# A change to a kernel

A Trainium2 kernel in raw Bass. Each change is traced through the code before it is run; then its result is given, and at the end why.

## The inputs

From the reference program:

~~~python
kernel_name = 'mk_gnn_resnorm_d2_gnn_r32_b1bfe8'
~~~

The reference program's inputs, by name, type and shape:

~~~text
x: float32 [3125, 16]
src: int32 [100000]
dst: int32 [100000]
edge_attr_16: float32 [100000, 16]
L0_gnn_W_msg: float32 [16, 256]
L0_gnn_b_msg: float32 [256]
L0_gnn_W_attn: float32 [16, 256]
L0_gnn_b_attn: float32 [256]
L1_gnn_eps1: float32 []
L1_gnn_w1a: float32 [16, 16]
L1_gnn_b1a: float32 [16]
L1_gnn_w1b: float32 [16, 16]
L1_gnn_b1b: float32 [16]
L1_gnn_eps2: float32 []
L1_gnn_w2a: float32 [16, 16]
L1_gnn_b2a: float32 [16]
L1_gnn_w2b: float32 [16, 16]
L1_gnn_b2b: float32 [16]
~~~

## The kernel

This version passes the check below. Parts that the changes do not touch are left out, as marked.

~~~python
from contextlib import ExitStack
import concourse.bass as bass
from concourse import mybir
F32 = mybir.dt.float32
BF16 = mybir.dt.bfloat16
FP16 = mybir.dt.float16
I32 = mybir.dt.int32
ALU = mybir.AluOpType
ACT = mybir.ActivationFunctionType
AX = mybir.AxisListType
P = 128
N = 3125
E = 100000
F = 16
C = F * F
NT = -(-N // P)
NP = NT * P
G = 8
GROUPS = (E + N * (G - 1)) // G
T = -(-GROUPS // (3 * P)) * 3
S = T * P
ROW = 102
KROWS = 100
SR = 256
SROWS = -(-E // SR)
STEPS = -(-(T + NT) // 4) * 4
WIN = 20
NW = NP // WIN
WG = 16
CW = WIN * NT
EU = 3
UNITS = -(-E // (EU * P))
ET = UNITS * EU
LOOPS = ((E // G) // (3 * P) + 1, T // 3)
JOINS = ((E // G // P + NT + 3) // 4, STEPS // 4)
CH = 3 * P
BIG = 1.0e30
FAR = 3.0e38
FLAG = N
PREP = 8
PP = 125
PC = E // PP // PREP
EPS = 1e-5
EXACT = 256
BLOCKS = [(n0, min(512, NP - n0)) for n0 in range(0, NP, 512)]
NB = len(BLOCKS)
assert GROUPS <= S and PP * PC * PREP == E and NW % WG == 0 and NW * WIN == NP
def ge(eng, sema, value):
    if not isinstance(value, int) or value > 0:
        eng.wait_ge(sema, value)
def program(nc, x, src, dst, ef, w_msg, b_msg, w_att, b_att, gin, out):
    with ExitStack() as ctx:
        def sem(name):
            return ctx.enter_context(nc.semaphore(name))
        def sb(name, shape, dt, at=ctx):
            return at.enter_context(nc.sbuf_tensor(name, shape, dt))
        def dram(name, shape, dt):
            return nc.dram_tensor(name, shape, dt).ap()
        edge_rows = dram("edge_rows", (E + G, ROW), BF16)
        x_table = dram("x_table", (FLAG + N, F), F32)
        dst_rows = dram("dst_rows", (SROWS, SR), I32)
        start_row_d = dram("start_row_d", (NP + 8,), F32)
        g0_row_d = dram("g0_row_d", (NP,), F32)
# ... lines 64 to 70 left out
        bank = [ctx.enter_context(nc.psum_tensor(f"bank{i}", [P, 512], F32)) for i in range(8)]
        turned = bank[4][:, :].bitcast(BF16)
        identf = sb("identf", [P, P], F32)
        identb = sb("identb", [P, P], BF16)
        iotaf = sb("iotaf", [P, P], F32)
        iota_key = sb("iota_key", [P, CW], FP16)
        iota_lo = sb("iota_lo", [P, P], FP16)
        ones_row = sb("ones_row", [1, P], F32)
        w500 = sb("w500", [P, NW], F32)
        wst = sb("wst", [KROWS, 2 * C], BF16)
# ... lines 81 to 84 left out
        win_unit = sb("win_unit", [1, NW + 1], I32)
        kb = sb("kb", [P, ET], F32)
        lo = sb("lo", [P, ET], BF16)
        setup = ExitStack()
        r_a = sb("r_a", [1, NP + 8], F32, setup)
        r_b = sb("r_b", [1, NP], F32, setup)
        r_c = sb("r_c", [1, NP], F32, setup)
        r_g = sb("r_g", [1, NP], F32, setup)
        r_i = sb("r_i", [1, NP], I32, setup)
        ef_in = sb("ef_in", [PP, 2, PC, F], F32, setup)
        resid = sb("resid", [PP, PC, F], F32, setup)
        rows = sb("rows", [PP, 2, PC, ROW], BF16, setup)
        src_i = sb("src_i", [PP, PREP, PC], I32, setup)
        node_id = sb("node_id", [P, NT], F32, setup)
        pads = sb("pads", [P, 512], F32, setup)
        ones_t = sb("ones_t", [PP, N * F // PP], F32, setup)
        pad_end = sb("pad_end", [1, 8], F32, setup)
        pads_i = sb("pads_i", [1, SR], I32, setup)
        found_r = sb("found_r", [P, NT], F32, setup)
# ... lines 104 to 126 left out
        gm = sb("gm", [P, 4, T], F32, tables)
        gid = sb("gid", [P, T], F32, tables)
        estf = sb("estf", [P, T], F32, tables)
        eslot = sb("eslot", [P, T, G], F32, tables)
        wf = sb("wf", [F + 1, 2 * C], F32, tables)
        wh = sb("wh", [F + 1, 3, 2 * C], BF16, tables)
        wflag = sb("wflag", [1, 2 * C], BF16, tables)
# ... lines 134 to 147 left out
        level1 = ExitStack()
        blk = sb("blk", [P, 3, G, ROW], BF16, level1)
        eft = sb("eft", [KROWS, 3, G, P], BF16, level1)
        hb = sb("hb", [P, 3, G, F], F32, level1)
        em = sb("em", [P, 3, G, 2, C], F32, level1)
        mx = sb("mx", [P, 2, C], F32, level1)
        spb = sb("spb", [P, 3, 3 * C], F32, level1)
        estc = sb("estc", [P, 3], I32, level1)
        idxi = sb("idxi", [P, 3, G], I32, level1)
        est_i = sb("est_i", [P, T + 1], I32, level1)
        empty = sb("empty", [P, T * G], I32, level1)
        level1.close()
        scans = ExitStack()
        fence = sb("fence", [P, S + 1], BF16, scans)
# ... lines 162 to 177 left out
        ginx = ExitStack()
# ... lines 179 to 201 left out
        extra = sb("extra", [3 * F, 512], F32, ginx)
        hn = sb("hn", [P, NT, F], F32, ginx)
        hn2 = sb("hn2", [P, NT, F], F32, ginx)
        ginx.close()
        (
            const_ready, pool_step, dve_step, in_x, in_last, in_src, pad_out, last_ready, last_bcast,
            rows_found, search_in, start_ready, start_turned, start_kept, start_out, row_in, row_ready,
            row_out, nm_in, nm_turned, scatter_ready, scattered, table_in, carry_ready, carry_turned,
            carry_scanned, carry_back, owner_ready, owner_out, owner_in, fence_ready, fence_out,
# ... lines 211 to 215 left out
            hot_used, win_ps, win_ev, gin_in, xs_ready, conv_ps, conv_ev, xt_ps, xt_ev, hid_ps, hid_ev, map2,
            lsm_e, lsm_s, lsm_l, y_ready, out_done, zero_ready, x_zero, lo_ready, sq_done, acc_zero,
            tile_hot_ready, step_owners, left_ready, left_or, left_out, left_past, any_ready, any_turned,
            flag_ready, zeros_out, left_in, left_ps, left_kept, sums_out, extra_in, agg_ready
        ) = [sem(n) for n in (
            "const_ready pool_step dve_step in_x in_last in_src pad_out last_ready last_bcast rows_found "
            "search_in start_ready start_turned start_kept start_out row_in row_ready row_out nm_in nm_turned "
            "scatter_ready scattered table_in carry_ready carry_turned carry_scanned carry_back owner_ready "
            "owner_out owner_in fence_ready fence_out owners_turned tables_ready w_in w_split w_out wk_ready "
# ... lines 225 to 228 left out
            "win_ps win_ev gin_in xs_ready conv_ps conv_ev xt_ps xt_ev hid_ps hid_ev map2 lsm_e lsm_s lsm_l "
            "y_ready out_done zero_ready x_zero lo_ready sq_done acc_zero tile_hot_ready step_owners left_ready "
            "left_or left_out left_past any_ready any_turned flag_ready zeros_out left_in left_ps left_kept "
            "sums_out extra_in agg_ready").split()]
        ef_ld = [sem(f"ef_ld{i}") for i in range(2)]
        rows_out = [sem(f"rows_out{i}") for i in range(2)]
        blk_in = [sem(f"blk_in{i}") for i in range(3)]
        h_in = [sem(f"h_in{i}") for i in range(3)]
        spill_out = [sem(f"spill_out{i}") for i in range(3)]
        md_in = [sem(f"md_in{i}") for i in range(4)]
        def loops(eng):
            return eng.value_load(counts[0:1, 0:1], min_val=LOOPS[0] - 3, max_val=LOOPS[1] - 3) + 3
        def joins(eng):
            return eng.value_load(counts[0:1, 1:2], min_val=JOINS[0] - 3, max_val=JOINS[1] - 3) + 3
        def dense_windows(eng):
            return eng.value_load(counts[0:1, 2:3], min_val=0, max_val=NW - 1) + 1
        def window_units(engine, v):
            return nc.values_load_multi_w_load_instructions(win_unit[0:1, bass.ds(WG * v, WG + 1)], [engine], min_val=0,
                                                            max_val=UNITS - 1)[1]
        block = ctx.enter_context(nc.Block())
        @block.sync
        def _(sp):
# ... lines 251 to 255 left out
            sp.dma_start(dst_rows[0:SROWS - 1, :], dst[0:(SROWS - 1) * SR].rearrange("(r c) -> r c", c=SR)).then_inc(pad_out, 16)
            sp.dma_start(dst_rows[SROWS - 1:SROWS, 0:last], dst[(SROWS - 1) * SR:E].rearrange("(a c) -> a c", a=1)).then_inc(pad_out, 16)
            sp.dma_start(dst_rows[SROWS - 1:SROWS, last:SR], pads_i[0:1, 0:SR - last]).then_inc(pad_out, 16)
            sp.dma_start(x_table[0:N, :], x).then_inc(x_out, 16)
            sp.dma_start(x_table[FLAG:FLAG + N, :].rearrange("(p r) f -> p (r f)", p=PP), ones_t[:, :]).then_inc(x_out, 16)
            sp.dma_start(group_table.rearrange("(t p) k -> t (p k)", p=P), pads[0:T, 0:4 * P]).then_inc(x_out, 16)
            sp.dma_start(edge_rows[E:E + G, :].rearrange("(a e) r -> a (e r)", a=1),
                         pads[0:1, 0:G * ROW // 2].bitcast(BF16)).then_inc(x_out, 16)
            sp.wait_ge(start_kept, 1)
            sp.dma_start(start_row_d[0:NP].rearrange("(t p) -> t p", p=P), start_t[:, :]).then_inc(start_out, 16)
            sp.dma_start(start_row_d[NP:NP + 8].rearrange("(a p) -> a p", a=1), pad_end[0:1, :]).then_inc(start_out, 16)
            sp.wait_ge(start_out, 32)
            sp.dma_start(r_a[0:1, :], start_row_d.rearrange("(a p) -> a p", a=1)).then_inc(row_in, 16)
            sp.dma_start(r_b[0:1, :], start_row_d[1:NP + 1].rearrange("(a p) -> a p", a=1)).then_inc(row_in, 16)
            sp.wait_ge(row_ready, 1)
            sp.dma_start(g0_row_d.rearrange("(a p) -> a p", a=1), r_g[0:1, :]).then_inc(row_out, 16)
            sp.dma_start(slot_row_d.rearrange("(a p) -> a p", a=1), r_c[0:1, :]).then_inc(row_out, 16)
            sp.wait_ge(row_out, 32)
            sp.dma_start(nm4[:, 0, :], g0_row_d.rearrange("(t p) -> t p", p=P)).then_inc(nm_in, 16)
            sp.dma_start(nm4[:, 1, :], slot_row_d.rearrange("(t p) -> t p", p=P)).then_inc(nm_in, 16)
            sp.dma_start(nm4[:, 2, :], start_row_d[1:NP + 1].rearrange("(t p) -> t p", p=P)).then_inc(nm_in, 16)
            sp.dma_start(nm4[:, 3, :], start_row_d[0:NP].rearrange("(t p) -> t p", p=P)).then_inc(nm_in, 16)
            sp.wait_ge(scattered, 16 * NT)
            sp.dma_start(gt[:, :, :], group_table.rearrange("(t p) k -> t p k", p=P)).then_inc(table_in, 16)
            sp.wait_ge(owner_ready, 1)
            sp.dma_start(owner_d[1:S + 1].rearrange("(t p) -> t p", p=P), gs[:, 0, :]).then_inc(owner_out, 16)
            sp.dma_start(owner_d[0:1].rearrange("(a p) -> a p", a=1), minus_1[0:1, 0:1]).then_inc(owner_out, 16)
            sp.wait_ge(owner_out, 32)
            sp.dma_start(own_p[:, :], owner_d[0:S].rearrange("(t p) -> t p", p=P)).then_inc(owner_in, 16)
            sp.wait_ge(fence_ready, 1)
            sp.dma_start(fence_d[0:S].rearrange("(t p) -> t p", p=P), fence_r[:, :]).then_inc(fence_out, 16)
            sp.dma_start(fence_d[S:S + 1].rearrange("(a p) -> a p", a=1), fence_end[0:1, 0:1]).then_inc(fence_out, 16)
            def spill(t, b):
                sp.wait_ge(sums_kept, t + 1)
                sp.dma_start(group_sums[bass.ds(t, 1)].rearrange("a p c -> p (a c)"), spb[:, b, :]).then_inc(spill_out[b], 16)
            for t in range(3):
                spill(t, t)
            n3 = loops(sp)
            with sp.Fori(1, n3) as i:
                for b in range(3):
                    spill(3 * i + b, b)
            for b in range(3):
                sp.wait_ge(spill_out[b], 16 * n3)
            sp.wait_ge(fence_out, 32)
            sp.dma_start(fence[:, :], fence_d.rearrange("(a p) -> a p", a=1).to_broadcast([P, S + 1])).then_inc(fence_in, 16)
            sp.wait_ge(scans_ready, 1)
            def load(k, b):
                ge(sp, node_ps, k - 3)
                sp.nop(nofuse=True)
                tile = sp.value_load(step_tile[0:1, bass.ds(k, 1)], min_val=0, max_val=T - 1)
                sp.dma_start(md[:, b, :], group_sums[bass.ds(tile, 1)].rearrange("a p c -> p (a c)")).then_inc(md_in[b], 16)
# ... lines 307 to 354 left out
        def _(pool):
            done = [0]
            def link(ins):
                done[0] += 1
                ins.then_inc(pool_step, 1)
                pool.wait_ge(pool_step, done[0])
            def iota(t, pattern, channel=0):
                link(pool.iota(t, pattern, base=0, channel_multiplier=channel, allow_small_or_imprecise_dtypes=True))
            link(pool.memset(pads[:, :], 0.0))
            link(pool.memset(pad_end[:, :], float(E)))
            link(pool.memset(pads_i[:, :], 2 * NP))
            link(pool.memset(rl_i[:, :], 2 * NP))
            link(pool.memset(ones_row[:, :], 1.0))
            link(pool.memset(ones_t[:, :], 1.0))
            iota(iotaf[:, :], [[1, P]])
            iota(iota_key[:, :], [[1, CW]])
            iota(iota_lo[:, :], [[1, P]])
            iota(node_id[:, :], [[P, NT]], 1)
            iota(w500[:, :], [[CW, NW]])
            for m in (identf, identb):
# ... lines 375 to 377 left out
            pool.sem_inc(const_ready, 4)
            pool.memset(rows[:, :, :, 96:99], 1.0).then_inc(pre_fill, 1)
            pool.memset(rows[:, :, :, 99:100], 0.0).then_inc(pre_fill, 1)
            pool.wait_ge(rows_found, 1)
            pool.wait_ge(pad_out, 48)
            for t in range(NT):
                pool.indirect_dma_start(srow[:, t, :], None, dst_rows,
                                        bass.IndirectOffsetOnAxis(ap=found_i[:, t:t + 1], axis=0)).then_inc(search_in, 16)
            pool.wait_ge(row_ready, 1)
            iota(gid[:, :], [[P, T]], 1)
            iota(eslot[:, :, :], [[0, T], [1, G]])
            iota(kst[:, :], [[1, STEPS]])
            link(pool.memset(wflag[:, 0:C], -BIG / FLAG))
            link(pool.memset(wflag[:, C:2 * C], 0.0))
            link(pool.memset(fence_end[:, :], -BIG))
            link(pool.memset(minus_1[:, :], -1.0))
            link(pool.memset(er[:, 0, :, :], 0))
            link(pool.memset(er[:, 1, :, :], -4 * NP))
            pool.sem_inc(fill_ready, 3)
            pool.wait_ge(scatter_ready, 1)
            pool.wait_ge(x_out, 64)
            for t in range(NT):
                pool.indirect_dma_start(group_table, bass.IndirectOffsetOnAxis(ap=slot_i[:, t:t + 1], axis=0),
                                        pay[:, t, :], None, bounds_check=S - 1, oob_is_err=False).then_inc(scattered, 16)
            pool.wait_ge(tables_ready, 1)
            base = done[0]
            def fetch(t, b):
                ge(pool, rows_turned, t - 2)
                pool.nop(nofuse=True)
                pool.tensor_copy(estc[:, b:b + 1], est_i[:, bass.ds(t, 1)]).then_inc(pool_step, 1)
                pool.wait_ge(pool_step, base + 1 if isinstance(t, int) and t == 0 else base + 2 * t)
                pool.nop(nofuse=True)
                pool.indirect_dma_start(blk[:, b, :, :].rearrange("p g r -> p (g r)"), None, edge_rows,
                                        bass.IndirectOffsetOnAxis(ap=estc[:, b:b + 1], axis=0)).then_inc(blk_in[b], 16)
            def gather(t, b, i):
                pool.wait_ge(blk_in[b], 16 * (i + 1))
                ge(pool, h_in[b], 16 * G * i)
                ge(pool, slot_scored, G * (t - 2))
                pool.nop(nofuse=True)
                srcs = blk[:, b, :, :].rearrange("p g r -> p (g r)").bitcast(I32)\
                    .rearrange("p (g r) -> p g r", g=G)[:, :, KROWS // 2]
                pool.tensor_tensor(idxi[:, b, :], srcs, empty[:, bass.ds(t * G, G)], ALU.add).then_inc(pool_step, 1)
                pool.wait_ge(pool_step, base + 2 * t + 3)
                pool.nop(nofuse=True)
                for j in range(G):
                    pool.indirect_dma_start(hb[:, b, j, :], None, x_table,
                                            bass.IndirectOffsetOnAxis(ap=idxi[:, b, j:j + 1], axis=0)).then_inc(h_in[b], 16)
            n3 = loops(pool)
            n4 = joins(pool)
            fetch(0, 0)
            for t in range(3):
                fetch(t + 1, (t + 1) % 3)
                gather(t, t, 0)
            with pool.Fori(1, n3) as i:
                for b in range(3):
                    fetch(3 * i + b + 1, (b + 1) % 3)
                    gather(3 * i + b, b, i)
            pool.wait_ge(blk_in[0], 16 * n3 + 16)
            pool.nop(nofuse=True)
            pool.wait_ge(fence_in, 16)
            past = -(-(S + 1) * 2 // (8 * C)) + 1
            pool.memset(acc[:, past:NT + 1, :], 0.0).then_inc(acc_zero, 1)
            pool.wait_ge(scans_ready, 1)
            pool.memset(acc[:, 2:past, :], 0.0).then_inc(acc_zero, 1)
            pool.wait_ge(mc_done, 4 * n4)
            pool.nop(nofuse=True)
            pool.memset(x_sb[:, :, :], 0.0).then_inc(x_zero, 1)
        @block.tensor
        def _(pe):
            pe.wait_ge(const_ready, 4)
            pe.wait_ge(last_ready, 1)
# ... lines 449 to 476 left out
            def turn(t, b):
                pe.wait_ge(flag_done, t + 1)
                ge(pe, eft_done, t)
                for j in range(G):
                    mm = pe.transpose(turned[0:KROWS, j * P:(j + 1) * P], blk[:, b, j, 0:KROWS], identb[:, :])
                mm.then_inc(rows_turned, 1)
            def message(t, b, j):
                if j == 0:
                    pe.wait_ge(eft_done, t + 1)
                ge(pe, slot_scored, G * t + j - 3)
                pe.matmul(bank[j % 4][:, :], eft[:, b, j, :], wst[:, :], start=True, stop=True).then_inc(slot_product, 1)
# ... lines 488 to 502 left out
            def step(t, b, before=3, left=3):
                def totals(*slots):
                    for j in slots:
                        if before >= 2:
                            total(t - 2, (b + 1) % 3, j)
                totals(0, 1, 2)
                if before >= 1:
                    turn_max(t - 1, (b + 2) % 3)
                totals(3)
                for j in (4, 5):
                    message(t, b, j)
                totals(4)
                for j in (6, 7):
                    message(t, b, j)
                totals(5)
                if left >= 2:
                    turn(t + 2, (b + 2) % 3)
                totals(6)
                for j in range(4):
                    if left >= 1:
                        message(t + 1, (b + 1) % 3, j)
                totals(7)
# ... lines 525 to 547 left out
            def to_nodes(k, b):
                pe.wait_ge(wmul_done, k + 1)
                ge(pe, node_add, k - 3)
                pe.matmul(bank[4 + b][:, :], own_hot[:, b, :], md[:, b, C:3 * C], start=True, stop=True).then_inc(node_ps, 1)
            def join(k, b, more=True):
                if more:
                    turn_back(k + 2, (b + 2) % 4)
                to_nodes(k, b)
# ... lines 556 to 635 left out
        def _(act):
            ef_v = ef.rearrange("(p c e) f -> p c (e f)", p=PP, c=PREP)
            rows_v = edge_rows[0:E, :].rearrange("(p c e) r -> p c (e r)", p=PP, c=PREP)
            act.dma_start(src_i[:, :, :], src.rearrange("(p c e) -> p c e", p=PP, c=PREP)).then_inc(in_src, 16)
            for c in range(2):
                act.dma_start(ef_in[:, c, :, :].rearrange("p e f -> p (e f)"), ef_v[:, c]).then_inc(ef_ld[c], 16)
            act.wait_ge(pre_fill, 2)
            def raise_rows(c):
                b = c % 2
                act.wait_ge(ef_ld[b], 16 * (c // 2 + 1))
                ge(act, rows_out[b], 16 * (c // 2))
                act.activation(rows[:, b, :, 0:3 * F].rearrange("p e (k f) -> p e k f", k=3),
                               ef_in[:, b, :, :].unsqueeze(2).to_broadcast([PP, PC, 3, F]), ACT.Copy).then_inc(rows_high, 1)
                act.wait_ge(rows_resid, c + 1)
                act.activation(rows[:, b, :, 3 * F:5 * F].rearrange("p e (k f) -> p e k f", k=2),
                               resid[:, :, :].unsqueeze(2).to_broadcast([PP, PC, 2, F]), ACT.Copy).then_inc(rows_mid, 1)
                if c + 2 < PREP:
                    act.wait_ge(rows_high, c + 1)
                    act.dma_start(ef_in[:, b, :, :].rearrange("p e f -> p (e f)"), ef_v[:, c + 2]).then_inc(ef_ld[b], 16)
                act.wait_ge(rows_done, 2 * (c + 1))
                act.dma_start(rows_v[:, c], rows[:, b, :, :].rearrange("p e r -> p (e r)")).then_inc(rows_out[b], 16)
            for c in range(5):
                raise_rows(c)
# ... lines 659 to 678 left out
            def flags(t, b, i):
                act.wait_ge(blk_in[b], 16 * (i + 1))
                act.nop(nofuse=True)
                act.activation(blk[:, b, :, KROWS - 1], empty[:, bass.ds(t * G, G)], ACT.Copy).then_inc(flag_done, 1)
            def keep_turned(t, b):
                act.wait_ge(rows_turned, t + 1)
                ge(act, slot_product, G * (t - 2))
                act.activation(eft[:, b, :, :].rearrange("p g e -> p (g e)"), turned[0:KROWS, :], ACT.Copy).then_inc(eft_done, 1)
            def exps(t, b):
                for q in range(2):
                    act.wait_ge(shifted, 2 * t + q + 1)
                    act.activation(em[:, b, 4 * q:4 * q + 4, 0, :], em[:, b, 4 * q:4 * q + 4, 0, :], ACT.Exp).then_inc(exp_done, 1)
            def keep_max(t, b):
                act.wait_ge(max_turned, t + 1)
                act.nop(nofuse=True)
                act.activation(mt[:, :, bass.ds(t * P, P)], bank[6][:, 0:2 * P].rearrange("p (h g) -> p h g", h=2),
                               ACT.Copy).then_inc(max_kept, 1)
            def keep_sums(t, b, i):
                act.wait_ge(sum_done, t + 1)
                ge(act, spill_out[b], 16 * i)
                act.activation(spb[:, b, C:3 * C], bank[5][:, :], ACT.Copy).then_inc(sums_kept, 1)
            def step(t, b, i, before=3, left=3):
                if left >= 2:
                    keep_turned(t + 2, (b + 2) % 3)
                if before >= 1:
                    keep_max(t - 1, (b + 2) % 3)
                if before >= 2:
                    keep_sums(t - 2, (b + 1) % 3, i - 1 if b < 2 else i)
                exps(t, b)
                if left >= 3:
                    flags(t + 3, b, i + 1)
# ... lines 710 to 732 left out
            def factors(k, b):
                act.wait_ge(sub_done, k + 1)
                act.activation(md[:, b, 0:C], md[:, b, 0:C], ACT.Exp).then_inc(wexp_done, 1)
# ... lines 736 to 747 left out
            act.wait_ge(ln_var, 1)
            act.activation(st2[:, :], st1[:, :], ACT.Sqrt).then_inc(ln_sd, 1)
            act.wait_ge(zero_ready, 1)
            act.sem_inc(lo_ready, 1)
            def keep_counts(w, b):
                act.wait_ge(win_ps, w + 1)
                act.nop(nofuse=True)
                act.activation(cnt[:, :, bass.ds(w * WIN, WIN)],
                               bank[b][:, 0:CW].rearrange("p (n h) -> p h n", h=NT), ACT.Copy).then_inc(win_ev, 1)
# ... lines 757 to 796 left out
        def _(dve):
            done = [0]
            def link(ins):
                done[0] += 1
                ins.then_inc(dve_step, 1)
                dve.wait_ge(dve_step, done[0])
# ... lines 803 to 811 left out
            link(dve.tensor_tensor(less[:, :, 3 * fold:4 * fold], less[:, :, 0:fold], less[:, :, fold:2 * fold], ALU.add))
            link(dve.tensor_reduce(found_r[:, :], less[:, :, 3 * fold:SROWS], AX.X, ALU.add))
            dve.tensor_copy(found_i[:, :], found_r[:, :]).then_inc(rows_found, 1)
            dve.wait_ge(in_src, 16)
            def split_rows(c):
                b = c % 2
                dve.wait_ge(rows_high, c + 1)
                ge(dve, rows_mid, c)
                ge(dve, rows_done, 2 * c)
                dve.tensor_tensor(resid[:, :, :], ef_in[:, b, :, :], rows[:, b, :, 0:F], ALU.subtract).then_inc(rows_resid, 1)
                dve.tensor_copy(rows[:, b, :, :].rearrange("p e r -> p (e r)").bitcast(I32)
                                .rearrange("p (e r) -> p e r", e=PC)[:, :, KROWS // 2], src_i[:, c, :]).then_inc(rows_done, 1)
                dve.wait_ge(rows_mid, c + 1)
                dve.tensor_tensor(rows[:, b, :, 5 * F:6 * F], resid[:, :, :], rows[:, b, :, 3 * F:4 * F],
                                  ALU.subtract).then_inc(rows_done, 1)
# ... lines 827 to 925 left out
            link(dve.memset(est_i[:, T:T + 1], 0))
            link(dve.tensor_scalar(est_i[:, 0:T], estf[:, :], float(E), None, ALU.min))
            link(dve.tensor_tensor(eslot[:, :, :], eslot[:, :, :], estf[:, :].unsqueeze(2).to_broadcast([P, T, G]), ALU.add))
            link(dve.tensor_tensor(eslot[:, :, :], eslot[:, :, :], gm[:, 2, :].unsqueeze(2).to_broadcast([P, T, G]), ALU.is_ge))
            link(dve.tensor_scalar(empty[:, :], eslot[:, :, :].rearrange("p t g -> p (t g)"), float(FLAG), None, ALU.mult))
            dve.wait_ge(step_owners, 1)
            link(dve.tensor_copy(step_own[:, :], bank[6][:, 0:STEPS]))
            link(dve.tensor_tensor(step_own[:, :], bank[6][:, 2 * STEPS:3 * STEPS], step_own[:, :], ALU.subtract))
# ... lines 934 to 949 left out
            def score(t, b, j):
                dve.wait_ge(slot_product, G * t + j + 1)
                dve.tensor_tensor(em[:, b, j, :, :].rearrange("p a (i o) -> p a i o", i=F),
                                  bank[j % 4][:, :].rearrange("p (a i o) -> p a i o", a=2, i=F),
                                  hb[:, b, j, :].unsqueeze(1).unsqueeze(3).to_broadcast([P, 2, F, F]),
                                  ALU.mult).then_inc(slot_scored, 1)
            def weigh(t, b, q):
                dve.wait_ge(exp_done, 2 * t + q + 1)
                dve.tensor_tensor(em[:, b, 4 * q:4 * q + 4, 1, :], em[:, b, 4 * q:4 * q + 4, 1, :],
                                  em[:, b, 4 * q:4 * q + 4, 0, :], ALU.mult).then_inc(weighed, 1)
            def step(t, b, i, before=3):
                dve.wait_ge(h_in[b], 16 * G * (i + 1))
                ge(dve, sum_done, t - 2)
                for j in range(5):
                    score(t, b, j)
                dve.wait_ge(slot_scored, G * t + 4)
                dve.tensor_tensor(mx[:, :, :], em[:, b, 0:2, 0, :], em[:, b, 2:4, 0, :], ALU.max).then_inc(max_taken, 1)
                for q in range(2):
                    for j in ((5, 6), (7,))[q]:
                        score(t, b, j)
                    if q == 1 and before >= 1:
                        weigh(t - 1, (b + 2) % 3, 0)
                    dve.wait_ge(slot_scored, G * t + 6 + 2 * q)
                    dve.wait_ge(max_taken, 4 * t + q + 1)
                    dve.tensor_tensor(mx[:, :, :], mx[:, :, :], em[:, b, 4 + 2 * q:6 + 2 * q, 0, :], ALU.max).then_inc(max_taken, 1)
                if before >= 1:
                    weigh(t - 1, (b + 2) % 3, 1)
                dve.wait_ge(max_taken, 4 * t + 3)
                ge(dve, max_turned, t - 2)
                ge(dve, spill_out[b], 16 * i)
                dve.tensor_tensor(spb[:, b, 0:C], mx[:, 0, :], mx[:, 1, :], ALU.max).then_inc(max_taken, 1)
                dve.wait_ge(max_taken, 4 * t + 4)
                for q in range(2):
                    dve.tensor_tensor(em[:, b, 4 * q:4 * q + 4, 0, :], em[:, b, 4 * q:4 * q + 4, 0, :],
                                      spb[:, b, 0:C].unsqueeze(1).to_broadcast([P, 4, C]), ALU.subtract).then_inc(shifted, 1)
# ... lines 985 to 1017 left out
            def scale(k, b):
                dve.wait_ge(wexp_done, k + 1)
                dve.wait_ge(own_done, k + 1)
                sums = md[:, b, C:3 * C].rearrange("p (a c) -> p a c", a=2)
                dve.tensor_tensor(sums, sums, md[:, b, 0:C].unsqueeze(1).to_broadcast([P, 2, C]), ALU.mult).then_inc(wmul_done, 1)
# ... lines 1023 to 1082 left out
            dve.sem_inc(left_out, 16)
            dve.sem_inc(left_or, 1)
            hw = dense_windows(dve)
            def keep_left(w, b):
                with dve.If(w < hw):
                    dve.wait_ge(win_ev, w + 1)
                    dve.wait_ge(left_out, w * 16 + 16)
                    dve.wait_ge(left_or, w + 1)
                    dve.nop(nofuse=True)
                    dve.tensor_tensor(left[:, :].rearrange("p (n h) -> p n h", h=NT),
                                      bank[b][:, 0:CW].rearrange("p (n h) -> p n h", h=NT),
                                      cnt[:, :, bass.ds(w * WIN, WIN)].rearrange("p h n -> p n h"), ALU.subtract).then_inc(left_ready, 1)
                    dve.wait_ge(left_ready, w + 1)
                    dve.scalar_tensor_tensor(out=left_any[:, :], in0=left[:, :], scalar=0.0, in1=left_any[:, :],
                                             op0=ALU.not_equal, op1=ALU.max).then_inc(left_or, 1)
                dve.sem_inc(left_past, 1)
# ... lines 1099 to 1166 left out
def kernel(**inputs):
# ... lines 1168 to 1172 left out
    for name, value in inputs.items():
# ... lines 1174 to 1177 left out
        a[name] = nc.dram_tensor(f"in_{name}", v.shape, mybir.dt.from_np(v.dtype), kind="ExternalInput").ap()
    out = nc.dram_tensor("out_0", (N, F), F32, kind="ExternalOutput").ap()
# ... lines 1180 to 1185 left out
~~~

## The check

Each version is built for the chip and then run in the instruction-level simulator with its race detector on. The run must end, and the outputs must be finite and agree with the reference within bounds. A version can fail by a data race, a semaphore race, a deadlock, NaN or inf, wrong values, a read of memory that it has not written, or a refusal by the build. The simulator fills memory that was never written with NaN and refuses most reads of bytes that still belong to an earlier tile.

## Change 1, to the kernel above

~~~diff
--- before.py
+++ after.py
@@ -19,7 +19,7 @@
 GROUPS = (E + N * (G - 1)) // G
 T = -(-GROUPS // (3 * P)) * 3
 S = T * P
-ROW = 102
+ROW = 100
 KROWS = 100
 SR = 256
 SROWS = -(-E // SR)
@@ -36,7 +36,12 @@
 CH = 3 * P
 BIG = 1.0e30
 FAR = 3.0e38
-FLAG = N
+HBLK = G * P
+NBLK = -(-E // HBLK)
+HST = 3
+HCH = 7
+HPRE = 19
+HSTEPS = 96
 PREP = 8
 PP = 125
 PC = E // PP // PREP
@@ -44,7 +49,7 @@
 EXACT = 256
 BLOCKS = [(n0, min(512, NP - n0)) for n0 in range(0, NP, 512)]
 NB = len(BLOCKS)
-assert GROUPS <= S and PP * PC * PREP == E and NW % WG == 0 and NW * WIN == NP
+assert NBLK <= HSTEPS + 2 and HSTEPS <= 3 * LOOPS[0] and GROUPS <= S and PP * PC * PREP == E and NW % WG == 0 and NW * WIN == NP
 def ge(eng, sema, value):
     if not isinstance(value, int) or value > 0:
         eng.wait_ge(sema, value)
@@ -57,7 +62,7 @@
         def dram(name, shape, dt):
             return nc.dram_tensor(name, shape, dt).ap()
         edge_rows = dram("edge_rows", (E + G, ROW), BF16)
-        x_table = dram("x_table", (FLAG + N, F), F32)
+        h_rows = dram("h_rows", (NBLK * HBLK, F), F32)
         dst_rows = dram("dst_rows", (SROWS, SR), I32)
         start_row_d = dram("start_row_d", (NP + 8,), F32)
         g0_row_d = dram("g0_row_d", (NP,), F32)
@@ -73,8 +78,6 @@
         identf = sb("identf", [P, P], F32)
         identb = sb("identb", [P, P], BF16)
         iotaf = sb("iotaf", [P, P], F32)
-        iota_key = sb("iota_key", [P, CW], FP16)
-        iota_lo = sb("iota_lo", [P, P], FP16)
         ones_row = sb("ones_row", [1, P], F32)
         w500 = sb("w500", [P, NW], F32)
         wst = sb("wst", [KROWS, 2 * C], BF16)
@@ -85,6 +88,8 @@
         win_unit = sb("win_unit", [1, NW + 1], I32)
         kb = sb("kb", [P, ET], F32)
         lo = sb("lo", [P, ET], BF16)
+        src_ring = sb("src_ring", [P, 2, HCH, G], I32)
+        h_stage = sb("h_stage", [P, HST, G, F], F32)
         setup = ExitStack()
         r_a = sb("r_a", [1, NP + 8], F32, setup)
         r_b = sb("r_b", [1, NP], F32, setup)
@@ -94,10 +99,8 @@
         ef_in = sb("ef_in", [PP, 2, PC, F], F32, setup)
         resid = sb("resid", [PP, PC, F], F32, setup)
         rows = sb("rows", [PP, 2, PC, ROW], BF16, setup)
-        src_i = sb("src_i", [PP, PREP, PC], I32, setup)
         node_id = sb("node_id", [P, NT], F32, setup)
         pads = sb("pads", [P, 512], F32, setup)
-        ones_t = sb("ones_t", [PP, N * F // PP], F32, setup)
         pad_end = sb("pad_end", [1, 8], F32, setup)
         pads_i = sb("pads_i", [1, SR], I32, setup)
         found_r = sb("found_r", [P, NT], F32, setup)
@@ -153,9 +156,9 @@
         mx = sb("mx", [P, 2, C], F32, level1)
         spb = sb("spb", [P, 3, 3 * C], F32, level1)
         estc = sb("estc", [P, 3], I32, level1)
-        idxi = sb("idxi", [P, 3, G], I32, level1)
         est_i = sb("est_i", [P, T + 1], I32, level1)
-        empty = sb("empty", [P, T * G], I32, level1)
+        real = sb("real", [P, T * G], BF16, level1)
+        empty = sb("empty", [P, T * G], BF16, level1)
         level1.close()
         scans = ExitStack()
         fence = sb("fence", [P, S + 1], BF16, scans)
@@ -202,9 +205,11 @@
         extra = sb("extra", [3 * F, 512], F32, ginx)
         hn = sb("hn", [P, NT, F], F32, ginx)
         hn2 = sb("hn2", [P, NT, F], F32, ginx)
+        iota_key = sb("iota_key", [P, CW], FP16, ginx)
+        iota_lo = sb("iota_lo", [P, P], FP16, ginx)
         ginx.close()
         (
-            const_ready, pool_step, dve_step, in_x, in_last, in_src, pad_out, last_ready, last_bcast,
+            const_ready, pool_step, dve_step, in_x, in_last, pad_out, last_ready, last_bcast,
             rows_found, search_in, start_ready, start_turned, start_kept, start_out, row_in, row_ready,
             row_out, nm_in, nm_turned, scatter_ready, scattered, table_in, carry_ready, carry_turned,
             carry_scanned, carry_back, owner_ready, owner_out, owner_in, fence_ready, fence_out,
@@ -216,9 +221,9 @@
             hot_used, win_ps, win_ev, gin_in, xs_ready, conv_ps, conv_ev, xt_ps, xt_ev, hid_ps, hid_ev, map2,
             lsm_e, lsm_s, lsm_l, y_ready, out_done, zero_ready, x_zero, lo_ready, sq_done, acc_zero,
             tile_hot_ready, step_owners, left_ready, left_or, left_out, left_past, any_ready, any_turned,
-            flag_ready, zeros_out, left_in, left_ps, left_kept, sums_out, extra_in, agg_ready
+            flag_ready, zeros_out, left_in, left_ps, left_kept, sums_out, extra_in, agg_ready, h_masked, h_ready, iotas_ready, fetched
         ) = [sem(n) for n in (
-            "const_ready pool_step dve_step in_x in_last in_src pad_out last_ready last_bcast rows_found "
+            "const_ready pool_step dve_step in_x in_last pad_out last_ready last_bcast rows_found "
             "search_in start_ready start_turned start_kept start_out row_in row_ready row_out nm_in nm_turned "
             "scatter_ready scattered table_in carry_ready carry_turned carry_scanned carry_back owner_ready "
             "owner_out owner_in fence_ready fence_out owners_turned tables_ready w_in w_split w_out wk_ready "
@@ -229,13 +234,25 @@
             "win_ps win_ev gin_in xs_ready conv_ps conv_ev xt_ps xt_ev hid_ps hid_ev map2 lsm_e lsm_s lsm_l "
             "y_ready out_done zero_ready x_zero lo_ready sq_done acc_zero tile_hot_ready step_owners left_ready "
             "left_or left_out left_past any_ready any_turned flag_ready zeros_out left_in left_ps left_kept "
-            "sums_out extra_in agg_ready").split()]
+            "sums_out extra_in agg_ready h_masked h_ready iotas_ready fetched").split()]
         ef_ld = [sem(f"ef_ld{i}") for i in range(2)]
         rows_out = [sem(f"rows_out{i}") for i in range(2)]
         blk_in = [sem(f"blk_in{i}") for i in range(3)]
         h_in = [sem(f"h_in{i}") for i in range(3)]
         spill_out = [sem(f"spill_out{i}") for i in range(3)]
         md_in = [sem(f"md_in{i}") for i in range(4)]
+        src_ld = [sem(f"src_ld{i}") for i in range(2)]
+        h_got = [sem(f"h_got{i}") for i in range(HST)]
+        h_out = [sem(f"h_out{i}") for i in range(HST)]
+        def blocks_by(t):
+            return min(NBLK, HPRE + 5 * t // 6)
+        def load_src(eng, c):
+            n = min(HCH, E // HBLK - c * HCH)
+            part = src[c * HCH * HBLK:(c * HCH + n) * HBLK].rearrange("(c p j) -> p c j", p=P, j=G)
+            eng.dma_start(src_ring[:, c % 2, 0:n, :], part).then_inc(src_ld[c % 2], 16)
+            if n < HCH:
+                rest = E - (c * HCH + n) * HBLK
+                eng.dma_start(src_ring[0:rest // G, c % 2, n, :], src[E - rest:E].rearrange("(p j) -> p j", j=G)).then_inc(src_ld[c % 2], 16)
         def loops(eng):
             return eng.value_load(counts[0:1, 0:1], min_val=LOOPS[0] - 3, max_val=LOOPS[1] - 3) + 3
         def joins(eng):
@@ -256,17 +273,26 @@
             sp.dma_start(dst_rows[0:SROWS - 1, :], dst[0:(SROWS - 1) * SR].rearrange("(r c) -> r c", c=SR)).then_inc(pad_out, 16)
             sp.dma_start(dst_rows[SROWS - 1:SROWS, 0:last], dst[(SROWS - 1) * SR:E].rearrange("(a c) -> a c", a=1)).then_inc(pad_out, 16)
             sp.dma_start(dst_rows[SROWS - 1:SROWS, last:SR], pads_i[0:1, 0:SR - last]).then_inc(pad_out, 16)
-            sp.dma_start(x_table[0:N, :], x).then_inc(x_out, 16)
-            sp.dma_start(x_table[FLAG:FLAG + N, :].rearrange("(p r) f -> p (r f)", p=PP), ones_t[:, :]).then_inc(x_out, 16)
             sp.dma_start(group_table.rearrange("(t p) k -> t (p k)", p=P), pads[0:T, 0:4 * P]).then_inc(x_out, 16)
             sp.dma_start(edge_rows[E:E + G, :].rearrange("(a e) r -> a (e r)", a=1),
                          pads[0:1, 0:G * ROW // 2].bitcast(BF16)).then_inc(x_out, 16)
+            def keep_h(n):
+                sp.wait_ge(h_got[n % HST], 16 * G * (n // HST + 1))
+                sp.dma_start(h_rows[n * HBLK:(n + 1) * HBLK, :].rearrange("(p j) f -> p (j f)", p=P),
+                             h_stage[:, n % HST, :, :].rearrange("p j f -> p (j f)")).then_inc(h_out[n % HST], 16)
+                if n % HCH == HCH - 1 and n // HCH + 2 < NBLK // HCH:
+                    load_src(sp, n // HCH + 2)
+            for n in range(5):
+                keep_h(n)
             sp.wait_ge(start_kept, 1)
             sp.dma_start(start_row_d[0:NP].rearrange("(t p) -> t p", p=P), start_t[:, :]).then_inc(start_out, 16)
             sp.dma_start(start_row_d[NP:NP + 8].rearrange("(a p) -> a p", a=1), pad_end[0:1, :]).then_inc(start_out, 16)
+            keep_h(5)
             sp.wait_ge(start_out, 32)
             sp.dma_start(r_a[0:1, :], start_row_d.rearrange("(a p) -> a p", a=1)).then_inc(row_in, 16)
             sp.dma_start(r_b[0:1, :], start_row_d[1:NP + 1].rearrange("(a p) -> a p", a=1)).then_inc(row_in, 16)
+            for n in range(6, 10):
+                keep_h(n)
             sp.wait_ge(row_ready, 1)
             sp.dma_start(g0_row_d.rearrange("(a p) -> a p", a=1), r_g[0:1, :]).then_inc(row_out, 16)
             sp.dma_start(slot_row_d.rearrange("(a p) -> a p", a=1), r_c[0:1, :]).then_inc(row_out, 16)
@@ -275,27 +301,38 @@
             sp.dma_start(nm4[:, 1, :], slot_row_d.rearrange("(t p) -> t p", p=P)).then_inc(nm_in, 16)
             sp.dma_start(nm4[:, 2, :], start_row_d[1:NP + 1].rearrange("(t p) -> t p", p=P)).then_inc(nm_in, 16)
             sp.dma_start(nm4[:, 3, :], start_row_d[0:NP].rearrange("(t p) -> t p", p=P)).then_inc(nm_in, 16)
+            for n in range(10, 12):
+                keep_h(n)
             sp.wait_ge(scattered, 16 * NT)
             sp.dma_start(gt[:, :, :], group_table.rearrange("(t p) k -> t p k", p=P)).then_inc(table_in, 16)
+            for n in range(12, 14):
+                keep_h(n)
             sp.wait_ge(owner_ready, 1)
             sp.dma_start(owner_d[1:S + 1].rearrange("(t p) -> t p", p=P), gs[:, 0, :]).then_inc(owner_out, 16)
             sp.dma_start(owner_d[0:1].rearrange("(a p) -> a p", a=1), minus_1[0:1, 0:1]).then_inc(owner_out, 16)
             sp.wait_ge(owner_out, 32)
             sp.dma_start(own_p[:, :], owner_d[0:S].rearrange("(t p) -> t p", p=P)).then_inc(owner_in, 16)
+            keep_h(14)
             sp.wait_ge(fence_ready, 1)
             sp.dma_start(fence_d[0:S].rearrange("(t p) -> t p", p=P), fence_r[:, :]).then_inc(fence_out, 16)
             sp.dma_start(fence_d[S:S + 1].rearrange("(a p) -> a p", a=1), fence_end[0:1, 0:1]).then_inc(fence_out, 16)
             def spill(t, b):
                 sp.wait_ge(sums_kept, t + 1)
                 sp.dma_start(group_sums[bass.ds(t, 1)].rearrange("a p c -> p (a c)"), spb[:, b, :]).then_inc(spill_out[b], 16)
-            for t in range(3):
-                spill(t, t)
+            for n in range(15, HPRE):
+                keep_h(n)
+            for t in range(HSTEPS):
+                for n in range(blocks_by(t), blocks_by(t + 1)):
+                    keep_h(n)
+                if t >= 3:
+                    spill(t - 3, t % 3)
             n3 = loops(sp)
-            with sp.Fori(1, n3) as i:
+            with sp.Fori(HSTEPS // 3 - 1, n3) as i:
                 for b in range(3):
                     spill(3 * i + b, b)
             for b in range(3):
                 sp.wait_ge(spill_out[b], 16 * n3)
+            sp.wait_ge(fetched, 1)
             sp.wait_ge(fence_out, 32)
             sp.dma_start(fence[:, :], fence_d.rearrange("(a p) -> a p", a=1).to_broadcast([P, S + 1])).then_inc(fence_in, 16)
             sp.wait_ge(scans_ready, 1)
@@ -365,10 +402,7 @@
             link(pool.memset(pads_i[:, :], 2 * NP))
             link(pool.memset(rl_i[:, :], 2 * NP))
             link(pool.memset(ones_row[:, :], 1.0))
-            link(pool.memset(ones_t[:, :], 1.0))
             iota(iotaf[:, :], [[1, P]])
-            iota(iota_key[:, :], [[1, CW]])
-            iota(iota_lo[:, :], [[1, P]])
             iota(node_id[:, :], [[P, NT]], 1)
             iota(w500[:, :], [[CW, NW]])
             for m in (identf, identb):
@@ -378,62 +412,88 @@
             pool.sem_inc(const_ready, 4)
             pool.memset(rows[:, :, :, 96:99], 1.0).then_inc(pre_fill, 1)
             pool.memset(rows[:, :, :, 99:100], 0.0).then_inc(pre_fill, 1)
+            def collect(n):
+                k, c = n % HST, n // HCH
+                if n % HCH == 0:
+                    pool.wait_ge(src_ld[c % 2], 16 * (c // 2 + 1) if (c + 1) * HCH * HBLK <= E else 16 * (c // 2 + 2))
+                ge(pool, h_out[k], 16 * (n // HST))
+                for j in range(G):
+                    pool.indirect_dma_start(h_stage[:, k, j, :], None, x,
+                                            bass.IndirectOffsetOnAxis(ap=src_ring[:, c % 2, n % HCH, j:j + 1], axis=0)).then_inc(h_got[k], 16)
+            for n in range(3):
+                collect(n)
             pool.wait_ge(rows_found, 1)
             pool.wait_ge(pad_out, 48)
             for t in range(NT):
                 pool.indirect_dma_start(srow[:, t, :], None, dst_rows,
                                         bass.IndirectOffsetOnAxis(ap=found_i[:, t:t + 1], axis=0)).then_inc(search_in, 16)
+            for n in range(3, 11):
+                collect(n)
             pool.wait_ge(row_ready, 1)
             iota(gid[:, :], [[P, T]], 1)
             iota(eslot[:, :, :], [[0, T], [1, G]])
             iota(kst[:, :], [[1, STEPS]])
-            link(pool.memset(wflag[:, 0:C], -BIG / FLAG))
+            link(pool.memset(wflag[:, 0:C], -BIG))
             link(pool.memset(wflag[:, C:2 * C], 0.0))
             link(pool.memset(fence_end[:, :], -BIG))
             link(pool.memset(minus_1[:, :], -1.0))
             link(pool.memset(er[:, 0, :, :], 0))
             link(pool.memset(er[:, 1, :, :], -4 * NP))
             pool.sem_inc(fill_ready, 3)
+            collect(11)
             pool.wait_ge(scatter_ready, 1)
-            pool.wait_ge(x_out, 64)
+            pool.wait_ge(x_out, 32)
             for t in range(NT):
                 pool.indirect_dma_start(group_table, bass.IndirectOffsetOnAxis(ap=slot_i[:, t:t + 1], axis=0),
                                         pay[:, t, :], None, bounds_check=S - 1, oob_is_err=False).then_inc(scattered, 16)
+            for n in range(12, HPRE):
+                collect(n)
             pool.wait_ge(tables_ready, 1)
             base = done[0]
-            def fetch(t, b):
+            def fetch(t, b, index, rows):
                 ge(pool, rows_turned, t - 2)
                 pool.nop(nofuse=True)
-                pool.tensor_copy(estc[:, b:b + 1], est_i[:, bass.ds(t, 1)]).then_inc(pool_step, 1)
-                pool.wait_ge(pool_step, base + 1 if isinstance(t, int) and t == 0 else base + 2 * t)
-                pool.nop(nofuse=True)
                 pool.indirect_dma_start(blk[:, b, :, :].rearrange("p g r -> p (g r)"), None, edge_rows,
-                                        bass.IndirectOffsetOnAxis(ap=estc[:, b:b + 1], axis=0)).then_inc(blk_in[b], 16)
-            def gather(t, b, i):
-                pool.wait_ge(blk_in[b], 16 * (i + 1))
-                ge(pool, h_in[b], 16 * G * i)
+                                        bass.IndirectOffsetOnAxis(ap=index, axis=0)).then_inc(blk_in[b], 16)
                 ge(pool, slot_scored, G * (t - 2))
                 pool.nop(nofuse=True)
-                srcs = blk[:, b, :, :].rearrange("p g r -> p (g r)").bitcast(I32)\
-                    .rearrange("p (g r) -> p g r", g=G)[:, :, KROWS // 2]
-                pool.tensor_tensor(idxi[:, b, :], srcs, empty[:, bass.ds(t * G, G)], ALU.add).then_inc(pool_step, 1)
-                pool.wait_ge(pool_step, base + 2 * t + 3)
+                pool.indirect_dma_start(hb[:, b, :, :].rearrange("p g f -> p (g f)"), None, h_rows[0:rows, :],
+                                        bass.IndirectOffsetOnAxis(ap=index, axis=0)).then_inc(h_in[b], 16)
+            def fetch_early(t):
+                if t < NBLK:
+                    pool.wait_ge(h_out[t % HST], 16 * (t // HST + 1))
+                fetch(t, t % 3, est_i[:, t:t + 1], HBLK * (t + 1 if t < NBLK - 2 else NBLK))
+            def fetch_late(t, b):
+                pool.tensor_copy(estc[:, b:b + 1], est_i[:, bass.ds(t, 1)]).then_inc(pool_step, 1)
+                pool.wait_ge(pool_step, base + t - HSTEPS)
                 pool.nop(nofuse=True)
-                for j in range(G):
-                    pool.indirect_dma_start(hb[:, b, j, :], None, x_table,
-                                            bass.IndirectOffsetOnAxis(ap=idxi[:, b, j:j + 1], axis=0)).then_inc(h_in[b], 16)
+                fetch(t, b, estc[:, b:b + 1], HBLK * NBLK)
+            def raise_empty(t, b, i):
+                pool.wait_ge(h_in[b], 16 * (i + 1))
+                pool.nop(nofuse=True)
+                pool.tensor_tensor(hb[:, b, :, :], hb[:, b, :, :],
+                                   real[:, bass.ds(t * G, G)].unsqueeze(2).to_broadcast([P, G, F]), ALU.mult).then_inc(h_masked, 1)
+                pool.wait_ge(h_masked, t + 1)
+                pool.nop(nofuse=True)
+                pool.tensor_tensor(hb[:, b, :, :], hb[:, b, :, :],
+                                   empty[:, bass.ds(t * G, G)].unsqueeze(2).to_broadcast([P, G, F]), ALU.add).then_inc(h_ready, 1)
+            fetch_early(0)
+            for t in range(HSTEPS):
+                fetch_early(t + 1)
+                raise_empty(t, t % 3, t // 3)
+                for n in range(blocks_by(t), blocks_by(t + 1)):
+                    collect(n)
             n3 = loops(pool)
             n4 = joins(pool)
-            fetch(0, 0)
-            for t in range(3):
-                fetch(t + 1, (t + 1) % 3)
-                gather(t, t, 0)
-            with pool.Fori(1, n3) as i:
+            pool.wait_ge(h_out[(NBLK - 1) % HST], 16 * ((NBLK - 1) // HST + 1))
+            with pool.Fori(HSTEPS // 3, n3) as i:
                 for b in range(3):
-                    fetch(3 * i + b + 1, (b + 1) % 3)
-                    gather(3 * i + b, b, i)
+                    fetch_late(3 * i + b + 1, (b + 1) % 3)
+                    raise_empty(3 * i + b, b, i)
             pool.wait_ge(blk_in[0], 16 * n3 + 16)
+            pool.wait_ge(h_in[0], 16 * n3 + 16)
             pool.nop(nofuse=True)
+            pool.sem_inc(fetched, 1)
             pool.wait_ge(fence_in, 16)
             past = -(-(S + 1) * 2 // (8 * C)) + 1
             pool.memset(acc[:, past:NT + 1, :], 0.0).then_inc(acc_zero, 1)
@@ -442,6 +502,9 @@
             pool.wait_ge(mc_done, 4 * n4)
             pool.nop(nofuse=True)
             pool.memset(x_sb[:, :, :], 0.0).then_inc(x_zero, 1)
+            pool.wait_ge(x1_ready, 1)
+            pool.iota(iota_key[:, :], [[1, CW]], base=0, channel_multiplier=0, allow_small_or_imprecise_dtypes=True).then_inc(iotas_ready, 1)
+            pool.iota(iota_lo[:, :], [[1, P]], base=0, channel_multiplier=0, allow_small_or_imprecise_dtypes=True).then_inc(iotas_ready, 1)
         @block.tensor
         def _(pe):
             pe.wait_ge(const_ready, 4)
@@ -636,7 +699,8 @@
         def _(act):
             ef_v = ef.rearrange("(p c e) f -> p c (e f)", p=PP, c=PREP)
             rows_v = edge_rows[0:E, :].rearrange("(p c e) r -> p c (e r)", p=PP, c=PREP)
-            act.dma_start(src_i[:, :, :], src.rearrange("(p c e) -> p c e", p=PP, c=PREP)).then_inc(in_src, 16)
+            for c in range(2):
+                load_src(act, c)
             for c in range(2):
                 act.dma_start(ef_in[:, c, :, :].rearrange("p e f -> p (e f)"), ef_v[:, c]).then_inc(ef_ld[c], 16)
             act.wait_ge(pre_fill, 2)
@@ -652,7 +716,7 @@
                 if c + 2 < PREP:
                     act.wait_ge(rows_high, c + 1)
                     act.dma_start(ef_in[:, b, :, :].rearrange("p e f -> p (e f)"), ef_v[:, c + 2]).then_inc(ef_ld[b], 16)
-                act.wait_ge(rows_done, 2 * (c + 1))
+                act.wait_ge(rows_done, c + 1)
                 act.dma_start(rows_v[:, c], rows[:, b, :, :].rearrange("p e r -> p (e r)")).then_inc(rows_out[b], 16)
             for c in range(5):
                 raise_rows(c)
@@ -748,6 +812,7 @@
             act.wait_ge(ln_var, 1)
             act.activation(st2[:, :], st1[:, :], ACT.Sqrt).then_inc(ln_sd, 1)
             act.wait_ge(zero_ready, 1)
+            act.wait_ge(iotas_ready, 2)
             act.sem_inc(lo_ready, 1)
             def keep_counts(w, b):
                 act.wait_ge(win_ps, w + 1)
@@ -812,15 +877,12 @@
             link(dve.tensor_tensor(less[:, :, 3 * fold:4 * fold], less[:, :, 0:fold], less[:, :, fold:2 * fold], ALU.add))
             link(dve.tensor_reduce(found_r[:, :], less[:, :, 3 * fold:SROWS], AX.X, ALU.add))
             dve.tensor_copy(found_i[:, :], found_r[:, :]).then_inc(rows_found, 1)
-            dve.wait_ge(in_src, 16)
             def split_rows(c):
                 b = c % 2
                 dve.wait_ge(rows_high, c + 1)
                 ge(dve, rows_mid, c)
-                ge(dve, rows_done, 2 * c)
+                ge(dve, rows_done, c)
                 dve.tensor_tensor(resid[:, :, :], ef_in[:, b, :, :], rows[:, b, :, 0:F], ALU.subtract).then_inc(rows_resid, 1)
-                dve.tensor_copy(rows[:, b, :, :].rearrange("p e r -> p (e r)").bitcast(I32)
-                                .rearrange("p (e r) -> p e r", e=PC)[:, :, KROWS // 2], src_i[:, c, :]).then_inc(rows_done, 1)
                 dve.wait_ge(rows_mid, c + 1)
                 dve.tensor_tensor(rows[:, b, :, 5 * F:6 * F], resid[:, :, :], rows[:, b, :, 3 * F:4 * F],
                                   ALU.subtract).then_inc(rows_done, 1)
@@ -926,8 +988,9 @@
             link(dve.memset(est_i[:, T:T + 1], 0))
             link(dve.tensor_scalar(est_i[:, 0:T], estf[:, :], float(E), None, ALU.min))
             link(dve.tensor_tensor(eslot[:, :, :], eslot[:, :, :], estf[:, :].unsqueeze(2).to_broadcast([P, T, G]), ALU.add))
-            link(dve.tensor_tensor(eslot[:, :, :], eslot[:, :, :], gm[:, 2, :].unsqueeze(2).to_broadcast([P, T, G]), ALU.is_ge))
-            link(dve.tensor_scalar(empty[:, :], eslot[:, :, :].rearrange("p t g -> p (t g)"), float(FLAG), None, ALU.mult))
+            link(dve.tensor_tensor(eslot[:, :, :], eslot[:, :, :], gm[:, 2, :].unsqueeze(2).to_broadcast([P, T, G]), ALU.is_lt))
+            link(dve.tensor_copy(real[:, :], eslot[:, :, :].rearrange("p t g -> p (t g)")))
+            link(dve.tensor_scalar(empty[:, :], real[:, :], -1.0, 1.0, ALU.mult, ALU.add))
             dve.wait_ge(step_owners, 1)
             link(dve.tensor_copy(step_own[:, :], bank[6][:, 0:STEPS]))
             link(dve.tensor_tensor(step_own[:, :], bank[6][:, 2 * STEPS:3 * STEPS], step_own[:, :], ALU.subtract))
@@ -958,7 +1021,7 @@
                 dve.tensor_tensor(em[:, b, 4 * q:4 * q + 4, 1, :], em[:, b, 4 * q:4 * q + 4, 1, :],
                                   em[:, b, 4 * q:4 * q + 4, 0, :], ALU.mult).then_inc(weighed, 1)
             def step(t, b, i, before=3):
-                dve.wait_ge(h_in[b], 16 * G * (i + 1))
+                dve.wait_ge(h_ready, t + 1)
                 ge(dve, sum_done, t - 2)
                 for j in range(5):
                     score(t, b, j)
@@ -1083,6 +1146,7 @@
             dve.sem_inc(left_out, 16)
             dve.sem_inc(left_or, 1)
             hw = dense_windows(dve)
+            dve.wait_ge(iotas_ready, 2)
             def keep_left(w, b):
                 with dve.If(w < hw):
                     dve.wait_ge(win_ev, w + 1)
~~~

### Trace

1. The hunks in order.
- Constants: `ROW` 102→100; `FLAG` goes; `HBLK`=1024, `NBLK`=98, `HST`=3, `HCH`=7, `HPRE`=19, `HSTEPS`=96; the assert grows.
- DRAM: `x_table` becomes `h_rows` (100352×16).
- SBUF: iotas move into `ginx`; `src_ring` and `h_stage` are new; `src_i`, `ones_t`, `idxi` go; `empty` becomes BF16 beside `real`.
- Semaphores: `in_src` goes; `h_masked`, `h_ready`, `iotas_ready`, `fetched`, `src_ld`, `h_got`, `h_out` come; `load_src` and `blocks_by` are added.
- SP: `keep_h` is threaded through setup and 96 unrolled spill steps; `x_out` gets 32, not 64.
- Pool: `collect`, `fetch_early`, `fetch_late`, `raise_empty`, late iotas.
- ACT and DVE: `rows_done` counts one per chunk; masks change; `score` waits on `h_ready`.

2. Constants. 97·1024 = 99328, so block 97 holds 672 edges. `NBLK <= HSTEPS + 2` is 98 ≤ 98; `LOOPS[0]` is 12500//384+1 = 33, so 96 ≤ 99. Pad rows need `G * ROW // 2` = 400 of the 512 floats in `pads`. These hold.

3. Does `load_src` fill what `collect` reads? Chunk 13 has n = min(7, 97−91) = 6, then 672 more edges on 84 partitions, in slot 6. `collect(97)` reads 128 partitions there; partitions 84 to 127 hold valid indices from chunk 11, so rows past E get finite values. The wait is 16·(6+2) = 128: six earlier odd chunks give 96, plus 32. Reload of chunk 13 follows `keep_h(83)`, after every gather of chunk 11 has reached its count. Closed.

4. Setup order: could SP and Pool wait on each other? `collect(10)` needs block 7 out; `keep_h(7)` precedes SP's `row_ready` wait. `collect(11)` needs block 8, also before it. `collect(12..18)` need blocks 9 to 15; SP reaches 13 before `owner_ready`, 14 before `fence_ready`, 15 after it. Those two come from the chain after `table_in`, which SP issues before `keep_h(12)`. No cycle appears in the printed lines.

5. Main loop. `blocks_by(0)`=19, `blocks_by(48)`=59, `blocks_by(94)`=19+78=97, `blocks_by(95)`=19+79=98. Block 97 is therefore collected by Pool after `raise_empty(94)` and stored by SP in its iteration t=94. SP spills t−3, ending at 92, then `Fori(31, n3)` starts at 93. Pool continues at `Fori(32, n3)`, whose first fetch is 97, with `pool_step` at base+1. Counts agree.

6. Buffer reuse. `blk` slot t%3 waits `rows_turned` t−2, covering turn t−3. `hb` waits `slot_scored` 8(t−2), covering step t−3. Is `estc[b]` overwritten while the `edge_rows` gather of t−3 still reads it? The copy comes before `rows_turned` in `fetch_late(t)`. But `fetch(t-1)` waited `slot_scored` 8(t−3), so message (t−4, 7) was done; on PE it follows `turn(t-3)`, whose `flag_done` required `blk_in` of t−3. The `h_in` wait of `raise_empty(t-3)` covers the other gather. Closed.

7. Semaphore reuse. The next DMA on `h_in[b]` is issued after `raise_empty` passes; the next gathers on `h_got[k]` follow `h_out[k]` of n−3, whose store follows SP's wait. One user is in flight per semaphore, as the Trainium skill's DMA page asks.

8. Masks. `real` = eslot < end, `empty` = 1−real, so an empty slot gets h·0+1 = 1 and flag 1 against `wflag` −BIG: the same −1e30 as before. Both Pool operations are SBUF only, the second waits `h_masked`, and DVE waits `h_ready` t+1. `rows_done` now counts one per chunk on both printed sides. Closed.

9. Who orders `h_rows` stores against gathers? `fetch_early(t)` waits `h_out[t % HST]` for 16·(t//3+1), that is block t, and reads `h_rows[0:rows, :]` with rows = 1024(t+1) for t < 96. At t=0 that is block 0; at t=50, blocks 0 to 50, each waited for by its own earlier `fetch_early`. Starts are at most 8·(128t+127), so eight rows end by 1024(t+1). These trips close.

10. The last early trip is `fetch_early(96)`, made in Pool's t=95. Here `t < NBLK - 2` is 96 < 96, false, so the operand is `h_rows[0:100352, :]`, including block 97. The wait is `h_out[0]` ≥ 16·33, which is block 96. Block 97 is on `h_out[1]` (97%3), needing 16·33, and that wait, `pool.wait_ge(h_out[(NBLK - 1) % HST], ...)`, stands after the unrolled loop.

11. Does another edge order block 97's store before this gather? `collect(97)` waited `h_out[1]` ≥ 16·32, block 94. `rows_turned` 94 and `slot_scored` 752 go back to DVE step 93, which depends on spill 90, issued in SP's t=93, before `keep_h(97)` in t=94. None reaches completion of block 97's store. Queue order does not help either: the Trainium skill's DMA page gives completion only by the semaphore, and block 97 is issued after block 96.

12. Do actual indices touch block 97? Step 96 covers slots 12288 to 12415; at least 12500 groups exist, so starts end at or below row 99320 and the gathered rows at 99327. The values would be right; the overlap lies in the declared source range. A detector using resolved rows would see none; one using the operand would see an unordered write and read. The narrowed slices on the other 96 fetches show that the range was meant to carry the ordering.

13. Tail. `fetched` follows `blk_in[0]` and `h_in[0]` at 16·n3+16, so the fence load into the `scans` space follows the extra fetch. The late iotas follow `x1_ready`; DVE and ACT wait `iotas_ready` 2. windows and map_first are left out, so the aliasing in `ginx` cannot be checked here.

14. Weighing: values and counts close where printed. The one open pair is SP's store of block 97 against Pool's gather at step 96, whose operand spans all 98 blocks with only block 96 waited for. It is present on every schedule as a missing edge. The forecast is a data race on `h_rows`, with doubt over whether the detector takes the operand's range or the rows really read.

Verdict before the run: it fails with a data race (chance of passing: 39 in 100).

### Result

The version passed the check. It also gave the right result on a Trainium2 chip.

## Why change 1 passed

A near version failed with a data race:

~~~text
RaceCondition: Single-core race (core 0)
WRITE(fence) without proper synchronization with prior op WRITE(blk) that updates blk_in0 to 608, but this WRITE only waited on blk_in0 >= 592. Both are SDMA packets (numbered per (queue, engine) ring, over the whole run, in the order their producers registered them): prior is packets on SWDGE queue 0 (qPoolDynamic) engines 0,1,2,3,4,5,6,7,8,9,10,11,12,13,14,15 (#1056 on engine 0); current is packets on HWDGE queue of SP (qSPDynamicHW) engines 0,1,2,3,4,5,6,7,8,9,10,11,12,13,14,15 (#244 on engine 0): different DMA queues, and nothing but a waited semaphore orders packets across queues. Remedy: [cut]
[cut]
~~~

From that version to this one (the hunks that bear on the fault; 3 others are left out):

~~~diff
--- before.py
+++ after.py
@@ -333,4 +333,5 @@
             for b in range(3):
                 sp.wait_ge(spill_out[b], 16 * n3)
+            sp.wait_ge(fetched, 1)
             sp.wait_ge(fence_out, 32)
             sp.dma_start(fence[:, :], fence_d.rearrange("(a p) -> a p", a=1).to_broadcast([P, S + 1])).then_inc(fence_in, 16)
@@ -457,15 +458,15 @@
                 ge(pool, slot_scored, G * (t - 2))
                 pool.nop(nofuse=True)
-                pool.indirect_dma_start(hb[:, b, :, :].rearrange("p g f -> p (g f)"), None, h_rows,
+                pool.indirect_dma_start(hb[:, b, :, :].rearrange("p g f -> p (g f)"), None, h_rows[0:rows, :],
                                         bass.IndirectOffsetOnAxis(ap=index, axis=0)).then_inc(h_in[b], 16)
             def fetch_early(t):
                 if t < NBLK:
                     pool.wait_ge(h_out[t % HST], 16 * (t // HST + 1))
-                fetch(t, t % 3, est_i[:, t:t + 1])
+                fetch(t, t % 3, est_i[:, t:t + 1], HBLK * (t + 1 if t < NBLK - 2 else NBLK))
             def fetch_late(t, b):
                 pool.tensor_copy(estc[:, b:b + 1], est_i[:, bass.ds(t, 1)]).then_inc(pool_step, 1)
                 pool.wait_ge(pool_step, base + t - HSTEPS)
                 pool.nop(nofuse=True)
-                fetch(t, b, estc[:, b:b + 1])
+                fetch(t, b, estc[:, b:b + 1], HBLK * NBLK)
             def raise_empty(t, b, i):
                 pool.wait_ge(h_in[b], 16 * (i + 1))
@@ -493,4 +494,5 @@
             pool.wait_ge(h_in[0], 16 * n3 + 16)
             pool.nop(nofuse=True)
+            pool.sem_inc(fetched, 1)
             pool.wait_ge(fence_in, 16)
             past = -(-(S + 1) * 2 // (8 * C)) + 1
~~~

The riskiest place is the last, unused fetch. `fetch_late(3 * i + b + 1, ...)` also runs for step 3·n3, writing `blk` slot 0 and `hb` slot 0, and no step consumes them. `fence` is allocated after `level1.close()`, and the message reports it against `blk`.

The near version's message shows this: the last `WRITE(blk)` takes `blk_in0` to 608, while `WRITE(fence)` was ordered only after 592. With 592 = 16·37, n3 is 37, and 608 is 16·n3+16. Pool already waited for that value, but SP issued the fence load without hearing of it. Now Pool reaches `pool.sem_inc(fetched, 1)` after its waits on `blk_in[0]` and `h_in[0]`, and SP has `sp.wait_ge(fetched, 1)` before the load.

The kernel before change 1 had no such wait. There, `gather(t)` issued its row DMAs after `fetch(t + 1)` on the same queue, and DVE waited for them before the last spill. The Trainium skill's DMA page says that a semaphore increment lands only after that engine's earlier writes, so this likely protected it. Change 1 issues `hb` for step t before the `blk` fetch of t+1. The deciding rule, from the message and the same page: across queues only a waited semaphore orders packets.

The trace in hindsight. The forecast was wrong. Step 10's counts are right, and so is step 12's bound: 8·12415+7 = 99327, one row short of block 97 at 99328. Step 12 named both readings and step 14 kept the doubt, but the forecast then let the declared operand `h_rows[0:100352, :]` outweigh the rows really read, without a rule that the checker judges by the operand. The printed bound already showed no shared byte. The pass shows that the pair was not reported; likely it is judged by rows. The near version passed whole `h_rows` to every early fetch, yet the printed message names `fence` and `blk`.

Step 13 closed the real hazard in one sentence. It quoted the right count, but did not notice that moving the `hb` gather ahead of the next `blk` fetch removed an ordering, which made `fetched` necessary.

Step 7's "One user is in flight per semaphore" is loose: chunk 13 puts two DMAs on `src_ld[1]`, and eight gathers share each `h_got`. They are safe because the wait is for the full total.

Step 11's chain is loose too. All scores of DVE step 93 come before that step's `ge(dve, spill_out[b], 16 * i)`, so in the printed lines `slot_scored` 752 reaches back through step 92 only to spill 89, not spill 90. Its conclusion, that nothing there orders block 97's store, is unchanged.

To carry over. When a change reorders DMAs of one queue, check whether a later DMA's waited semaphore was covering an unconsumed earlier one, and whether another queue reuses that memory. For an indirect gather, bound the rows its indices can reach before calling a wide source operand a race.
